# A change to a kernel

A Trainium2 kernel in Tile. Each change is traced through the code before it is run; then its result is given, and at the end why.

## The inputs

The reference program's inputs, by name, type and shape:

~~~text
L0_attn_x: float32 [4, 512, 512]
L0_attn_W_DQ: float32 [128, 512]
L0_attn_W_UQ: float32 [2048, 128]
L0_attn_W_QR: float32 [1024, 128]
L0_attn_W_DKV: float32 [128, 512]
L0_attn_W_UK: float32 [2048, 128]
L0_attn_W_UV: float32 [2048, 128]
L0_attn_W_KR: float32 [64, 512]
L0_attn_W_O: float32 [512, 2048]
L0_ffn_W1: float32 [7, 512, 512]
L0_ffn_Wg: float32 [7, 512, 512]
L0_ffn_W2: float32 [7, 512, 512]
L0_ffn_Ws1: float32 [512, 512]
L0_ffn_Wsg: float32 [512, 512]
L0_ffn_Ws2: float32 [512, 512]
L0_ffn_gate_w: float32 [512, 7]
L0_ffn_gate_b: float32 [7]
L0_ffn_biases: float32 [7]
~~~

## The kernel

This version passes the check below. Parts that the changes do not touch are left out, as marked.

~~~python
import math
from contextlib import ExitStack, nullcontext
import concourse.bass as bass
import concourse.tile as tile
from concourse import mybir
from concourse.bass import ts
from concourse.masks import make_identity, make_upper_triangular
from concourse._compat import with_exitstack
F32 = mybir.dt.float32
BF16 = mybir.dt.bfloat16
I32 = mybir.dt.int32
AF = mybir.ActivationFunctionType
ALU = mybir.AluOpType
AX = mybir.AxisListType
PSUM = bass.MemoryType.PSUM
P = 128
B, S, D = 4, 512, 512
NT = B * S
NTT = NT // P
TPB = S // P
DC = D // P
H, DH, DHR, LAT = 16, 128, 64, 128
NPAIR = H // 2
NE, TOPK, FF = 7, 3, 512
# ... lines 25 to 31 stand in the diff
QK_SCALE = 1.0 / math.sqrt(DH + DHR)
PT_W = [S - kc * P for kc in range(TPB)]
@with_exitstack
def kernel_body(
    ctx: ExitStack,
    tc: tile.TileContext,
# ... lines 38 to 58 left out
):
    nc = tc.nc
    keep = tc.keep_in_program_order
    x_f = x.rearrange("b s d -> (b s) d")
    out_f = out.rearrange("b s d -> (b s) d")
    const = ctx.enter_context(tc.tile_pool(name="const", bufs=1))
# ... lines 65 to 74 left out
    acc = const.tile([P, NTT, D], F32, tag="acc", name="acc")
    xnT = const.tile([P, DC, NT], F32, tag="xnT", name="xnT")
    dram = ctx.enter_context(tc.tile_pool(name="dram", bufs=1, space=bass.MemoryType.DRAM))
    xn_d = dram.tile([NT * 4, D // 4], F32, tag="xn_d", name="xn_d")
    y_d = dram.tile([NBLK * P, D], F32, tag="y_d", name="y_d")
    m_d = dram.tile([H // 4, 7, P, D], F32, tag="m_d", name="m_d")
    pos_i = const.tile([P, NTT, TOPK], I32, tag="pos_i", name="pos_i")
    wk = const.tile([P, NTT, TOPK], F32, tag="wk", name="wk")
    idx_i = const.tile([P, 4, NBLK], I32, tag="idx_i", name="idx_i")
    es_i = const.tile([P, NUNIT], I32, tag="es_i", name="es_i")
    used_i = const.tile([P, 1], I32, tag="used_i", name="used_i")
    moe = ctx.enter_context(ExitStack())
    wb = moe.enter_context(tc.tile_pool(name="wb", bufs=1, side="right"))
    sw = moe.enter_context(tc.tile_pool(name="sw", bufs=1, side="right"))
    fps = moe.enter_context(tc.tile_pool(name="fps", bufs=2, space=PSUM))
    wbuf = [wb.tile([P, DC, D], F32, tag=f"w{i}", name=f"w{i}") for i in range(3)]
    wsum = [
        [wb.tile([P, 2, D // 2], F32, tag=f"f{i}_{k}", name=f"f{i}_{k}") for k in range(3)]
        for i in range(3)
    ]
# ... lines 95 to 102 stand in the diff
            for f in range(FC):
                for c in range(DC):
                    keep(
                        nc.tensor.matmul(
                            ps[:, ts(f, P)],
                            wt[:, c, ts(f, P)],
                            x_of(c),
                            start=(c == 0),
                            stop=(c == DC - 1),
                        )
                    )
            if ps is hp:
# ... lines 115 to 121 stand in the diff
        for f in range(FC):
            fix(
                nc.tensor.matmul(
                    yp, at_t[:, f, :], w[2][:, f, :], start=(f == 0), stop=(f == FC - 1)
                )
            )
        return yp
    def behind(eng):
        there = reversed(nc.cur_bb.bb.instructions)
        prev = next((i for i in there if i.engine == eng.engine), None)
        return tc.issue_after(prev) if prev is not None else nullcontext()
    def gather(blk, q):
        s, t = divmod(blk, TPB)
        if q == 0:
            xs[blk] = sw.tile([P, 4, P], F32, tag="xs", name=f"xs_{blk}", bufs=4)
        with behind(nc.gpsimd):
            nc.gpsimd.indirect_dma_start(
                out=xs[blk][:, q, :],
                out_offset=None,
                in_=xn_d[:, :],
                in_offset=bass.IndirectOffsetOnAxis(ap=idx_i[:, q, blk : blk + 1], axis=0),
                bounds_check=NT * 4 - 1,
            )
    xs, xT = {}, {}
# ... lines 146 to 152 stand in the diff
    BANK = (0, 1, 2, 0, 2, 0, 0)
    def first_factors(add, sub, a11, a12, a21, a22, s1, s2, s4, s3):
        add(s1, a21, a22)
        sub(s2, s1, a11)
        sub(s4, a12, s2)
        sub(s3, a11, a21)
        return a11, a12, s4, a22, s1, s2, s3
    def second_factors(sub, b11, b12, b21, b22, t1, t2, t4, t3):
        sub(t1, b12, b11)
        sub(t2, b22, t1)
        sub(t4, b21, t2)
        sub(t3, b22, b12)
        return b11, b21, b22, t4, t1, t2, t3
    def seven(a, b, banks, then, fix=lambda ins: None):
        used = set()
        for p in ORDER:
            k = BANK[p]
            for t in range(2):
                for j in range(2):
                    fix(
                        nc.tensor.matmul(
# ... lines 174 to 176 left out
                            start=(k not in used),
# ... lines 178 to 181 left out
                    used.add(k)
            then(p)
    last = [None]
    def load_in(dst, src):
        with tc.issue_after(last[0]) if last[0] is not None else nullcontext():
            last[0] = nc.sync.dma_start(dst, src).ins
    def load_unit(s, i, n):
        with tc.issue_after(last[0]) if last[0] is not None else nullcontext():
            e = nc.sync.value_load(es_i[0:1, s : s + 1], min_val=0, max_val=NE - 1)
            mine = (w1, wg, w2)[i][bass.ds(e, 1), :, :].rearrange("o d f -> (o d) f")
            last[0] = nc.sync.dma_start(wbuf[i][:, :, half[n]], rows(mine)[:, :, half[n]]).ins
    def turn4(dst, src, halves=False):
        for q in range(4):
            for r in range(4):
                to = dst[ts(r, 32), :, ts(q, 32)]
                if halves:
                    to = dst[ts(r, 32), :, ts(q // 2, 64)]
                    to = to.rearrange("f c (r i) -> f c i r", r=2)[:, :, ts(q % 2, 16), :]
                yield lambda to=to, q=q, r=r: keep(
                    nc.vector.transpose(to, src[ts(q, 32), :, ts(r, 32)])
                )
    V, G = nc.vector, nc.gpsimd
    def block(t):
# ... lines 205 to 210 left out
    def banks_of(tag, name):
        ps = []
        for k, t in enumerate((tag, tag, "tp")):
            ps.append(block(fps.tile([P, S], F32, tag=t, name=f"{name}_{k}")))
        return ps
    def product(name, tag, a, w, done, hooks):
        banks = banks_of(tag, name)
        def kept(i, k):
            t = sw.tile([P, D], F32, tag="v", name=f"v{i}_{name}", bufs=5)
            keep(nc.scalar.copy(block(t), banks[k]))
            return block(t)
        copies = {0: (1, 0), 5: (2, 0), 4: (5, 2), 6: (3, 0)}
        sums = {1: 1, 2: 2, 3: 0}
        def then(p):
# ... lines 225 to 228 left out
            if p in hooks:
                hooks[p]()
        seven(a, w, banks, then, keep)
    def product_h(name, at, a, w, hooks={}, fix=lambda ins: None, more=G):
        (c11, c12), (c21, c22) = blocks(at)
        v = {}
        def silu(*blocks):
            for c in blocks:
                keep(nc.scalar.activation(c, c, AF.Silu))
        def done(i, src):
# ... lines 239 to 247 stand in the diff
            elif i == -3:
                silu(c12, c22)
                keep(nc.scalar.activation(c21, src, AF.Silu))
        product(f"h{name}", "h", a, w, done, hooks)
    def product_g(name, at, a, w, hooks={}, fix=lambda ins: None, more=G):
        (c11, c12), (c21, c22) = blocks(at)
        v = {}
        def done(i, src):
            v[i] = src
            if i == -1:
                fix(V.tensor_add(v[1], src, v[1]))
                fix(V.tensor_mul(c11, c11, v[1]))
            elif i == -2:
                fix(V.tensor_add(v[2], src, v[2]))
                fix(V.tensor_mul(c12, c12, v[2]))
            elif i == -3:
                fix(V.tensor_mul(c21, src, c21))
            elif i == 3:
                fix(more.tensor_add(v[3], v[3], v[5]))
                fix(more.tensor_mul(c22, c22, v[3]))
        product(f"g{name}", "g", a, w, done, hooks)
        x = [block(sw.tile([P, S], F32, tag=f"as{i}", name=f"as{i}_{name}")) for i in (1, 2, 4)]
        return first_factors(
            lambda *t: fix(V.tensor_add(*t)),
            lambda *t: fix(V.tensor_sub(*t)),
            c11, c21, c12, c22, *x, c12,
        )
    def act_tile(name):
        return sw.tile([P, FC, S], F32, tag="at", name=f"at_{name}")
    def feature_factors(i, add, sub):
        (a11, a21), (a12, a22) = blocks(wbuf[i])
        return first_factors(add, sub, a11, a12, a21, a22, *wsum[i], a21)
    def weight_factors(sub):
        (b11, b12), (b21, b22) = blocks(wbuf[2])
# ... lines 282 to 288 stand in the diff
        def sub(*t):
            todo.append(lambda: keep(eng.tensor_sub(*t)))
        return add, sub
    def do(n):
        for op in todo[:n]:
            op()
        del todo[:n]
    def unit_work(s, k, hi):
        n = s + 1
        g = n if k < 14 else n + 1
        if s >= 0 or k >= 14:
            i = rows_of.get(g, 0)
            if k in GATHER and g < hi and i < 4 * TPB:
                gather(g * TPB + i // 4, i % 4)
                rows_of[g] = i + 1
        if k in (0, 2, 3, 4):
            if k == 0:
                fac["g"] = feature_factors(1, *later(V))
            do(1)
        if k in (5, 6, 7):
            if k == 5:
                fac["y"] = weight_factors(later(V)[1])
            do(2 if k == 6 else 1)
# ... lines 312 to 318 stand in the diff
            if k in (14, 15, 16, 17):
                turn(n * TPB + k - 14)
# ... lines 321 to 329 stand in the diff
    def unit_hooks(s, stage, hi, work):
        def hook(i):
            return lambda: work(s, 7 * stage + i, hi)
        return {p: hook(i) for i, p in enumerate(ORDER)}
    with tc.tile_pool(name="rt", bufs=1) as rt, tc.tile_pool(name="fwork", bufs=2) as fw:
        gw = rt.tile([P, DC, GE], F32, tag="gw", name="gw")
        gb = rt.tile([P, NE], F32, tag="gb", name="gb")
        eb = rt.tile([P, NE], F32, tag="eb", name="eb")
        def load_x(g):
            keep(nc.sync.dma_start(acc[:, g, :], x_f[ts(g, P), :]))
        def center(mv, rs, t):
            return mv[:, t, 0:1], rs[:, t : t + 1], ALU.subtract, ALU.mult
        def norm(g0, n):
            return scaled(g0, n, *statistics(g0, n))
        def statistics(g0, n):
            mv = fw.tile([P, n, 2], F32, tag=f"mv{n}", name=f"mv_{g0}")
            for t in range(n):
                st = fw.tile([P, 6], F32, tag="st", name=f"st_{g0}_{t}")
                keep(nc.vector.bn_stats(st, acc[:, g0 + t, :]))
                keep(nc.vector.bn_aggr(mv[:, t, :], st))
            ve = fw.tile([P, n], F32, tag=f"ve{n}", name=f"ve_{g0}")
            keep(nc.vector.tensor_scalar_add(ve, mv[:, :, 1], LN_EPS))
            sd = fw.tile([P, n], F32, tag=f"sd{n}", name=f"sd_{g0}")
            keep(nc.scalar.activation(sd, ve, AF.Sqrt))
            return mv, ve, sd
        def scaled(g0, n, mv, ve, sd):
            r0 = fw.tile([P, n], F32, tag=f"r0{n}", name=f"r0_{g0}")
            keep(nc.vector.reciprocal(r0, sd))
            nt = fw.tile([P, n], F32, tag=f"nt{n}", name=f"nt_{g0}")
            keep(nc.vector.tensor_mul(nt, r0, r0))
            keep(nc.vector.tensor_mul(nt, nt, ve))
            keep(nc.vector.tensor_scalar(nt, nt, -0.5, 1.5, ALU.mult, ALU.add))
            rs = fw.tile([P, n], F32, tag=f"rs{n}", name=f"rs_{g0}")
            keep(nc.vector.tensor_mul(rs, r0, nt))
            out = []
            for t in range(n):
                g = g0 + t
                if n == 1 or t % 2 == 0:
                    xp = fw.tile([P, 4, DC, 32], F32, tag="xp", name=f"xp_{g}")
                else:
                    xp = sw.tile([P, DC, P], F32, tag="xs", name=f"xp_{g}", bufs=4)
                    xp = xp.rearrange("p a (c j) -> p a c j", c=DC)
                if n == 1:
                    xn = sw.tile([P, D], F32, tag=("as1", "as2", "as4", "xt0")[g], name=f"xn_{g}")
                    keep(nc.vector.tensor_scalar(xn, acc[:, g, :], *center(mv, rs, t)))
                    nc.gpsimd.tensor_copy(xp, xn.rearrange("p (c a j) -> p a c j", c=DC, a=4))
                    out.append(xn)
                else:
                    src = acc[:, g, :].rearrange("p (c a j) -> p a c j", c=DC, a=4)
                    keep(nc.vector.tensor_scalar(xp, src, *center(mv, rs, t)))
                to = xn_d.rearrange("(n a) f -> n (a f)", a=4)[ts(g, P), :]
                keep(nc.sync.dma_start(to, xp.rearrange("p a c j -> p (a c j)")))
            if n == 1:
                return out[0]
            tag = "at" if g0 // n == 2 else "x"
            xq = sw.tile([P, DC, S], F32, tag=tag, name=f"xq_{g0}")
# ... lines 386 to 391 left out
        def turn_batch(b, xq):
            for t in range(TPB):
                to = xnT[:, :, ts(b * TPB + t, P)].rearrange("p c (q i) -> p q c i", q=4)
                src = xq[:, ts(t, 4), :].rearrange("p q (c j) -> p q c j", c=DC)
                keep(nc.vector.transpose(to, src))
        def turn_x(g, xn):
            tp = fps.tile([P, DC, P], F32, tag="tp", name=f"xt_{g}")
# ... lines 399 to 404 stand in the diff
                for b in range(B):
                    keep(
                        nc.tensor.matmul(
                            lgT_ps[ts(b, GE), :],
                            gw[:, c, :],
                            xnT[:, c, ts(b, S)],
                            start=(c == 0),
                            stop=(c == DC - 1),
                        )
                    )
            lgT = rt.tile([P, S], F32, tag="lgT", name="lgT")
# ... lines 416 to 420 left out
            full = [P, NTT, NE]
            def t3(tag, dt=F32):
                return rt.tile(full, dt, tag=tag, name=tag)
            def t2(tag):
                return rt.tile([P, NTT], F32, tag=tag, name=tag)
            def over_e(a):
                return a[:, :, None].to_broadcast(full)
            def over_g(a):
                return a[:, None, :].to_broadcast(full)
            pr = t3("pr")
            nc.vector.tensor_tensor(
                pr.rearrange("p (b t) e -> p b t e", b=B),
                lg.rearrange("p t (b e) -> p b t e", b=B)[:, :, :, :NE],
                gb[:, None, None, :].to_broadcast([P, B, TPB, NE]),
                ALU.add,
            )
            mx = t2("mx")
            nc.vector.tensor_reduce(mx, pr, AX.X, ALU.max)
            nc.vector.tensor_tensor(pr, pr, over_e(mx), ALU.subtract)
# ... lines 440 to 442 left out
            nc.vector.tensor_reduce(sm, pr, AX.X, ALU.add)
            nc.vector.reciprocal(sm, sm)
            nc.vector.tensor_tensor(pr, pr, over_e(sm), ALU.mult)
            bp = t3("bp")
            nc.vector.tensor_tensor(bp, pr, over_g(eb), ALU.add)
            before = rt.tile([P, NTT, NE, NE], F32, tag="before", name="before")
            nc.vector.memset(before, 0.0)
            for j in range(NE):
                for lo, hi, op in ((0, j, ALU.is_gt), (j + 1, NE, ALU.is_ge)):
                    if lo < hi:
                        nc.vector.tensor_tensor(
                            before[:, :, lo:hi, j],
                            bp[:, :, j : j + 1].to_broadcast([P, NTT, hi - lo]),
                            bp[:, :, lo:hi],
                            op,
                        )
            sel = t3("sel")
            nc.vector.tensor_reduce(sel, before, AX.X, ALU.add)
            nc.vector.tensor_scalar(sel, sel, TOPK - 0.5, None, ALU.is_lt)
            we = t3("we")
            nc.vector.tensor_mul(we, pr, sel)
            nc.vector.tensor_reduce(sm, we, AX.X, ALU.add)
            nc.vector.reciprocal(sm, sm)
            nc.vector.tensor_tensor(we, we, over_e(sm), ALU.mult)
            inc = [sel, t3("inc0"), t3("inc1")]
# ... lines 468 to 473 left out
            sel_b, exc_b = t3("sel_b", BF16), t3("exc_b", BF16)
            nc.vector.tensor_copy(sel_b, sel)
            nc.vector.tensor_sub(exc_b, src, sel)
            all_b = rt.tile([P, NE], BF16, tag="all_b", name="all_b")
            nc.vector.tensor_copy(all_b, src[:, NTT - 1, :])
            yield
            ps = fps.tile([P, NTT, NE], F32, tag="tp", name="pos_ps")
            keep(nc.tensor.matmul(ps, below_b, sel_b, start=True, stop=False))
# ... lines 482 to 493 stand in the diff
            first = rt.tile([P, NE + 1], F32, tag="first", name="first")
# ... lines 495 to 515 stand in the diff
                nc.vector.tensor_add(
                    nth[:, :, e : e + 1], nth[:, :, e - 1 : e], sel[:, :, e - 1 : e]
                )
            posk = rt.tile([P, NTT, TOPK], F32, tag="posk", name="posk")
            mk, tk = t3("mk"), t3("tk")
            for k in range(TOPK):
                nc.vector.scalar_tensor_tensor(mk, nth, float(k), sel, ALU.is_equal, ALU.mult)
                nc.vector.tensor_mul(tk, mk, pos)
                nc.vector.tensor_reduce(posk[:, :, k], tk, AX.X, ALU.add)
# ... lines 525 to 530 stand in the diff
            nc.vector.tensor_scalar(ri, pos_i, P - 1, None, ALU.bitwise_and)
            nc.vector.tensor_scalar(si, pos_i, 7, None, ALU.logical_shift_right)
            rf = rt.tile(pick, F32, tag="rf", name="rf")
            sf = rt.tile(pick, F32, tag="sf", name="sf")
            nc.vector.tensor_copy(rf, ri)
            nc.vector.tensor_copy(sf, si)
            tok = None
            for q in range(4):
                gs = slice(q * TPB, (q + 1) * TPB)
                oh = [P, TPB, TOPK, P]
                ohr = fw.tile(oh, BF16, tag="ohr", name=f"ohr_{q}", bufs=1)
                nc.vector.tensor_tensor(
                    ohr,
                    row_n[:, None, None, :].to_broadcast(oh),
                    rf[:, gs, :, None].to_broadcast(oh),
                    ALU.is_equal,
                )
                os_ = [P, TPB, TOPK, NBLK]
                ohs = fw.tile([P, TPB, TOPK, 2, NBLK], BF16, tag="ohs", name=f"ohs_{q}", bufs=1)
                eq = fw.tile(os_, F32, tag="eq", name=f"eq_{q}", bufs=1)
                nc.vector.tensor_tensor(
                    eq,
                    blk_n[:, None, None, :].to_broadcast(os_),
                    sf[:, gs, :, None].to_broadcast(os_),
                    ALU.is_equal,
                )
                nc.vector.tensor_scalar(ohs[:, :, :, 0, :], eq, part_n[:, 0:1], None, ALU.mult)
                nc.vector.tensor_tensor(
                    ohs[:, :, :, 1, :],
                    eq,
                    row_n[:, gs, None, None].to_broadcast(os_),
                    ALU.mult,
                )
                yield
                if tok is None:
                    tok = fps.tile([P, 2, NBLK], F32, tag="tp", name="tok_ps")
                for t in range(TPB):
                    for k in range(TOPK):
                        keep(
                            nc.tensor.matmul(
# ... lines 571 to 574 left out
                                stop=(q == t == 3 and k == TOPK - 1),
                            )
                        )
            tg = rt.tile([P, NBLK], F32, tag="tg", name="tg")
            nc.vector.tensor_scalar(tg, tok[:, 1, :], float(P), None, ALU.mult)
            nc.vector.tensor_tensor(tg, tg, tok[:, 0, :], ALU.add)
# ... lines 581 to 583 left out
            yield
            tq = fps.tile([P, 4, NBLK], F32, tag="tp", name="tq")
            for q in range(4):
                keep(nc.tensor.matmul(tq[:, q, :], row_of[:, q, :, :], tg, start=True, stop=True))
            nc.vector.tensor_scalar(idx_i, tq, 4.0, quarter_n[:, 0:1], ALU.mult, ALU.add)
# ... lines 589 to 595 stand in the diff
        def tokens(b):
            (b11, b12), (b21, b22) = blocks(xnT[:, :, ts(b, S)])
            x, ops = [], []
            def place(i):
                t = sw if i < 3 else fw
                x.append(block(t.tile([P, S], F32, tag=f"xt{i}", name=f"xt{i}_{b}", bufs=1)))
                return x[-1]
            def sub(*t):
                keep(V.tensor_sub(*t))
            t1, t2 = place(0), place(1)
            sub(t1, b12, b11)
            sub(t2, b22, t1)
            yield
            t3 = place(3)
            sub(t3, b22, b12)
            yield
            t4 = place(2)
            sub(t4, b21, t2)
            yield b11, b21, b22, t4, t1, t2, t3
# ... lines 615 to 617 left out
        def product_y(b, a, w, hooks={}, fix=lambda ins: None):
# ... lines 619 to 621 left out
            to = {1: c(0, 0), -1: c(0, 0), 2: c(0, 1), -2: c(0, 1)}
            to.update({5: c(1, 1), 3: c(1, 1), -3: c(1, 0)})
            def done(i, src):
                eng = G if i > 0 else V
                fix(eng.tensor_add(to[i], src, to[i]))
            product(f"ys{b}", "y", a, w, done, hooks)
        def load(dst, src):
            keep(nc.sync.dma_start(dst, src))
        load_x(0)
        load(shared[0], rows(ws1))
        load_x(1)
        load(shared[1], rows(wsg))
        load_x(2)
        load_x(3)
        load(shared[2], rows(ws2))
# ... lines 637 to 641 left out
        below_b = rt.tile([P, P], BF16, tag="below_b", name="below_b")
        make_upper_triangular(nc, below_b, 1.0, diag=False)
        ones_b = rt.tile([P, P], BF16, tag="ones_b", name="ones_b")
        nc.gpsimd.memset(ones_b, 1.0)
        row_n = rt.tile([P, P], F32, tag="row_n", name="row_n")
        blk_n = rt.tile([P, NBLK], F32, tag="blk_n", name="blk_n")
        by512 = rt.tile([P, B], F32, tag="by512", name="by512")
        part_n = rt.tile([P, 1], F32, tag="part_n", name="part_n")
        for t, n, step, mul in (
# ... lines 651 to 657 stand in the diff
        quarter_n = rt.tile([P, 1], F32, tag="quarter_n", name="quarter_n")
        row_of = rt.tile([P, 4, 4, 32], F32, tag="row_of", name="row_of")
        for q in range(4):
            nc.gpsimd.tensor_copy(
                row_of[:, q, :, :], ident[:, None, ts(q, 32)].to_broadcast([P, 4, 32])
            )
        none = rt.tile([P, P], F32, tag="none", name="none")
        nc.gpsimd.memset(none, 0.0)
        nc.gpsimd.memset(gw, 0.0)
        tiles = {0: norm(0, 1)}
        turn_x(0, tiles[0])
        tiles[1] = norm(1, 1)
        def between_0():
            tiles[2] = norm(2, 1)
            turn_x(1, tiles[1])
            tiles[3] = norm(3, 1)
            for g in range(2 * TPB, NTT):
                load_x(g)
            load(gw[:, :, :NE], gate_w.rearrange("(c p) e -> p c e", p=P))
            load(gb, gate_b[None, :].to_broadcast([P, NE]))
            load(eb, biases[None, :].to_broadcast([P, NE]))
        def between():
# ... lines 680 to 686 left out
        at, xq = None, {}
        for t in range(TPB):
            nxt = shared_in(t, between if t else between_0)
            if at is not None:
                shared_out(t - 1, at, keep)
            at = nxt
# ... lines 693 to 699 left out
        fs_h = feature_factors(0, gadd, gsub)
        x_of = parts_of(1)
        x_of()
        x_of()
        x1 = x_of()
        xq[3] = scaled(3 * TPB, TPB, *stats[3])
        turn_batch(2, xq.pop(2))
        last_tile = lambda: shared_out(TPB - 1, at, keep)
        at_1 = act_tile("s1")
        product_h("s1", at_1, fs_h, x1, {5: last_tile})
        fs_g = feature_factors(1, gadd, gsub)
        fs_y = weight_factors(gsub)
        turn_batch(3, xq.pop(3))
        for s in range(SURE, NUNIT):
            to = y_d[ts(s, S), :].rearrange("(t p) (c f) -> p t c f", p=P, f=P)
            for t in range(TPB):
                load(to[:, t], none[:, None, :].to_broadcast([P, FC, P]))
        x_of = parts_of(2)
        def route_and_sums():
            route()
            x_of()
        as_1 = product_g("s1", at_1, fs_g, x1, {4: route_and_sums, 6: x_of})
        x2 = x_of()
        route()
        at_2 = fw.tile([P, FC, S], F32, tag="at2", name="at_s2", bufs=1)
        product_h("s2", at_2, fs_h, x2, {4: route})
        product_y(1, as_1, fs_y, {4: route})
        x_of = parts_of(3)
        as_2 = product_g("s2", at_2, fs_g, x2, {4: x_of, 6: x_of})
        x3 = x_of()
        at_3 = act_tile("s3")
        product_h("s3", at_3, fs_h, x3, {0: route, 2: route})
        load_unit(0, 0, 0)
        load_unit(0, 0, 1)
        route()
        wanted = [(t, q) for t in range(TPB) for q in range(4)]
        def gathers(n):
            for t, q in wanted[:n]:
                gather(t, q)
            del wanted[:n]
        def first_gathers():
            route()
# ... lines 742 to 754 stand in the diff
    dqT = aw.tile([P, DC, LAT], F32, tag="dqT", name="dqT")
    dkvT = aw.tile([P, DC, LAT], F32, tag="dkvT", name="dkvT")
    krT = aw.tile([P, DC, P], F32, tag="krT", name="krT")
    qrT = aw.tile([P, NPAIR, P], F32, tag="qrT", name="qrT")
    a_h = aw.tile([P, H, LAT], F32, tag="a_h", name="a_h")
    stage = ExitStack()
    sg = stage.enter_context(tc.tile_pool(name="stage", bufs=1))
    def unit_out(s, a, w, hooks):
        def to(t, n):
            at = (s * TPB + 2 * t) * P
            return y_d[at : at + 2 * P, half[n]].rearrange("(j p) f -> p j f", p=P)
        v = {}
        def done(i, src):
            v[i] = src
            if i == -1:
                keep(V.tensor_add(v[1], src, v[1]))
                load_in(to(0, 0), v[1])
            elif i == 3:
                keep(V.tensor_add(v[3], v[3], v[5]))
                load_in(to(1, 1), v[3])
            elif i == -2:
                keep(V.tensor_add(v[2], src, v[2]))
                load_in(to(0, 1), v[2])
            elif i == -3:
                t = block(sw.tile([P, D], F32, tag="v", name=f"v4_r{s}", bufs=5))
                keep(nc.scalar.copy(t, src))
                load_in(to(1, 0), t)
        product(f"yr{s}", "y", a, w, done, hooks)
    def quarters(name, n=4):
        t = sg.tile([P, DC, n, 32], F32, tag="in", name=f"in_{name}", bufs=2)
        return t, [t[ts(a, 32)] for a in range(4)]
    def nothing():
        pass
    def turn_quarters(dst, t):
        to = dst.rearrange("p c (q i) -> p (c q) i", q=4)
        turned = lambda: keep(nc.vector.transpose(to, t.rearrange("p c q j -> p (c q) j")))
        return [nothing] * 15 + [turned]
    def turn_halves(dst, t):
        steps, n = [], t.shape[2]
        for q in range(4):
            to = dst[:, :, ts(q // 2, 64)].rearrange("f c (r i) -> f c i r", r=2)
            to = to[:, :, ts(q % 2, 16), :]
            steps.append(lambda to=to, q=q: keep(nc.vector.transpose(to, t[:, :, q % n, :])))
        return [nothing] * 12 + steps
    def piece_down(name, src, dst):
        def load():
            n = src.shape[0] // 32
            t, parts = quarters(name, n)
            of = src.rearrange("(q i) (c f) -> i c q f", i=32, c=DC)
            for a, part in enumerate(parts):
                load_in(part, of[:, :, :, ts(a, 32)])
            return t
        def first(t):
            return (turn_quarters if src.shape[0] == P else turn_halves)(dst, t)
        return load, first, None
    def piece_qr(q):
        def load():
            t, parts = quarters(f"qr{q}")
            for a, part in enumerate(parts):
                src = w_qr[q * 4 * P : (q + 1) * 4 * P, ts(a, 32)]
                load_in(
                    part.rearrange("i c q j -> i (c q) j"),
                    src.rearrange("(n i) j -> i n j", i=32),
                )
            return t
        def first(t):
# ... lines 821 to 824 left out
    def piece_a(q):
        def load():
            t = [sg.tile([P, 4, LAT], F32, tag=f"a{i}", name=f"in_a{q}_{i}") for i in range(2)]
            for i, src in enumerate((w_uq, w_uk)):
                load_in(t[i], four(src, q))
            return t
# ... lines 831 to 841 left out
    def piece_m(h):
        def load():
            if h % 4 == 0:
                uv[h // 4] = sg.tile([P, 4, LAT], F32, tag="uv", name=f"uv_{h // 4}", bufs=2)
                load_in(uv[h // 4], four(w_uv, h // 4))
            t, parts = quarters(f"m{h}")
            for a, part in enumerate(parts):
                src = w_o[:, h * DH + 32 * a : h * DH + 32 * a + 32]
                load_in(
                    part.rearrange("i c q j -> i (c q) j"),
                    src.rearrange("(n i) j -> i n j", i=32),
                )
            return t
        def first(t):
# ... lines 856 to 870 left out
        (b11, b12), (b21, b22) = ([m[:, :, half[n]] for n in range(2)] for m in (m0, m1))
# ... lines 872 to 874 left out
        of = second_factors(sub, b11, b12, b21, b22, *t, b12)
# ... lines 876 to 890 left out
    for k, (_, first, second) in enumerate(pieces):
# ... lines 892 to 903 left out
    def project(b, psum):
# ... lines 905 to 922 left out
        ps = []
# ... lines 924 to 958 left out
    def rotary_query(i, ps):
# ... lines 960 to 964 left out
        def copy():
            keep(nc.scalar.copy(raw, ps))
# ... lines 967 to 969 left out
    def query(i, j, ps):
# ... lines 971 to 974 left out
        def copy():
            keep(nc.scalar.copy(qc, ps))
        return copy
    def first_queries():
        copy, turn = rotary_query(0, fps.tile([P, S], F32, tag="tp", name="pq_r"))
        copy()
# ... lines 981 to 989 left out
    def attention_work(s):
        nonlocal hw
        if s == late:
            stage.close()
            hw = ctx.enter_context(tc.tile_pool(name="hw", bufs=2))
            for name, src in (("cosT", rope_c), ("sinT", rope_s)):
                tables.append(hw.tile([P, S], F32, tag=name, name=name, bufs=1))
# ... lines 997 to 1015 left out
    def work(s, k, hi):
        unit_work(s, k, hi)
        if k in QUARTER:
            attention_steps(4 * s + QUARTER[k])
        if k - 1 in QUARTER:
            attention_work(4 * s + QUARTER[k - 1])
        for step in steps[: POPS[k]]:
            step()
        del steps[: POPS[k]]
# ... lines 1025 to 1051 stand in the diff
    ps_s = ctx.enter_context(tc.tile_pool(name="ps_s", bufs=1, space=PSUM))
    ps_p = ctx.enter_context(tc.tile_pool(name="ps_p", bufs=3, space=PSUM))
    def psum(name):
        return ps_p.tile([P, S], F32, tag="pj", name=name)
    PT = {(0, 0): 0, (1, 0): S, (0, 2): 2 * S, (1, 2): 2 * S + 2 * P}
    PT.update({(0, 1): 3 * S, (0, 3): 3 * S + 3 * P, (1, 1): 4 * S, (1, 3): 4 * S + 3 * P})
# ... lines 1058 to 1092 left out
    def weights(i, bank, then, behind):
        pt = ap.tile([P, 5 * S], F32, tag="pt", name=f"pt_{i}")
        def clip(to, src):
            keep(nc.vector.tensor_scalar(to, src, CLIP, -CLIP, ALU.min, ALU.max))
        def exp(t):
            keep(nc.scalar.activation(t, t, AF.Exp, scale=QK_SCALE))
        def mask(t, at, k=1, step=P):
# ... lines 1100 to 1170 left out
        for j, ps in enumerate((bank("a1"), psum, psum, psum)):
# ... lines 1172 to 1176 left out
    def divide(q):
# ... lines 1178 to 1183 left out
        def add(*t):
# ... lines 1185 to 1196 left out
    def project_out(q, between=None, first_added=None):
# ... lines 1198 to 1208 left out
        def add(block, v):
# ... lines 1210 to 1212 left out
        def store(t, cols):
            if hp == NPAIR - 2:
                g = b * TPB + 2 * t
                to = out_f[g * P : (g + 2) * P, cols].rearrange("(t p) f -> p t f", p=P)
# ... lines 1217 to 1270 left out
    for i in range(n):
        more = i + 1 < n
        even = i % 2 == 0
        q = i // 2 - 1
        held = scores(i)
# ... lines 1276 to 1350 left out
~~~

## The check

Each version is built for the chip and then run in the instruction-level simulator with its race detector on. The run must end, and the outputs must be finite and agree with the reference within bounds. A version can fail by a data race, a semaphore race, a deadlock, NaN or inf, wrong values, a read of memory that it has not written, or a refusal by the build. The simulator fills memory that was never written with NaN and refuses most reads of bytes that still belong to an earlier tile. Tile gives a tile its slot at its first write; tiles of one tag take their slots in the order in which the code first writes them, while other ready work may be reordered; a deadlock over slots is found when the kernel is built.

## Change 1, to the kernel above

~~~diff
--- before.py
+++ after.py
@@ -25,7 +25,7 @@
 FC = FF // P
 NUNIT = (NT * TOPK + NE * (S - 1)) // S
 NBLK = NUNIT * TPB
-SURE = NT * TOPK // S + 1
+SURE = NT * TOPK // S
 GE = 32
 LN_EPS = 1e-5
 CLIP = 80.0
@@ -95,8 +95,7 @@
     half = [slice(0, S // 2), slice(S // 2, S)]
     def rows(src):
         return src.rearrange("(c p) f -> p c f", p=P)
-    def ffn_in(fw, name, w, x_of, between):
-        at = fw.tile([P, FC, P], F32, tag="at1", name=f"at_{name}")
+    def ffn_in(at, name, w, x_of, between):
         hp = fps.tile([P, S], F32, tag="h", name=f"h_{name}")
         gp = fps.tile([P, S], F32, tag="g", name=f"g_{name}")
         for ps, wt in ((hp, w[0]), (gp, w[1])):
@@ -115,7 +114,8 @@
                 between()
         sl = sw.tile([P, S], F32, tag="v", name=f"sl_{name}", bufs=5)
         keep(nc.scalar.activation(sl, hp, AF.Silu))
-        keep(nc.vector.tensor_mul(at.rearrange("p c n -> p (c n)"), gp, sl))
+        cols = [t.rearrange("p (c n) -> p c n", c=FC) for t in (gp, sl)]
+        keep(nc.vector.tensor_mul(at, *cols))
         return at
     def ffn_out(name, at_t, w, fix=lambda ins: None):
         yp = fps.tile([P, D], F32, tag="y", name=f"y_{name}")
@@ -146,7 +146,7 @@
     def turn(blk):
         s, t = divmod(blk, TPB)
         if t == 0:
-            xT[s] = sw.tile([P, DC, S], F32, tag="x", name=f"xT_{s}")
+            xT[s] = sw.tile([P, DC, S], F32, tag="x", name=f"xT_{s}") if s <= SURE else xT[SURE]
         to = xT[s][:, :, ts(t, P)].rearrange("p c (q i) -> p q c i", q=4)
         keep(nc.vector.transpose(to, xs.pop(blk).rearrange("p q (c j) -> p q c j", c=DC)))
     ORDER = (0, 1, 5, 4, 6, 2, 3)
@@ -239,9 +239,8 @@
             v[i] = src
             if i == -1:
                 fix(V.tensor_add(c11, src, v[1]))
-            elif i == 2:
+            elif i == 3:
                 silu(c11)
-            elif i == 3:
                 fix(more.tensor_add(c22, v[3], v[5]))
             elif i == -2:
                 fix(V.tensor_add(c12, src, v[2]))
@@ -282,7 +281,7 @@
         return second_factors(sub, b11, b12, b21, b22, *wsum[2], b12)
     GATHER = (*range(10), *range(15, 21))
     fac, todo = {}, []
-    rows_of = {}
+    rows_of, x_sums = {}, []
     def later(eng):
         def add(*t):
             todo.append(lambda: keep(eng.tensor_add(*t)))
@@ -312,7 +311,7 @@
         if n < hi:
             if k % 7 in (1, 6) and (s >= 0 or k >= 14):
                 load_unit(n, k // 7, int(k % 7 == 6))
-            if k in (9, 10, 11):
+            if k in (9, 10, 11) and n != SURE:
                 if k == 9:
                     fac["h"] = feature_factors(0, *later(V))
                 do(2 if k == 10 else 1)
@@ -321,9 +320,12 @@
             if k in (18, 19, 20):
                 if k == 18:
                     (b11, b12), (b21, b22) = blocks(xT[n])
-                    t = [sw.tile([P, S], F32, tag=f"xt{i}", name=f"xt{i}_r{n}") for i in range(3)]
+                    if n <= SURE:
+                        x_sums[:] = [
+                            sw.tile([P, S], F32, tag=f"xt{i}", name=f"xt{i}_r{n}") for i in range(3)
+                        ]
                     fac["x"] = second_factors(
-                        later(V)[1], b11, b12, b21, b22, *map(block, t), b12
+                        later(V)[1], b11, b12, b21, b22, *map(block, x_sums), b12
                     )
                 do(2 if k == 18 else 1)
         assert not todo or k not in (4, 7, 11, 20)
@@ -399,6 +401,43 @@
             for c in range(DC):
                 keep(nc.tensor.transpose(tp[:, c, :], xn[:, ts(c, P)], ident))
             keep(nc.scalar.copy(xnT[:, :, ts(g, P)], tp))
+        def expert_of_unit(first, left, unit):
+            per = [P, NUNIT, NE]
+            cmp = rt.tile(per, F32, tag="cmp", name="cmp")
+            es = rt.tile([P, 2, NUNIT], F32, tag="es", name="es")
+            u = blk_n[:, :NUNIT]
+            nc.vector.tensor_tensor(
+                cmp,
+                u[:, :, None].to_broadcast(per),
+                first[:, None, 1:].to_broadcast(per),
+                ALU.is_ge,
+            )
+            nc.vector.tensor_reduce(es[:, 0, :], cmp, AX.X, ALU.add)
+            full = rt.tile([P, NUNIT], F32, tag="full", name="full")
+            nc.vector.tensor_scalar(full, u, first[:, NE : NE + 1], None, ALU.is_lt)
+            nc.vector.tensor_mul(full, full, es[:, 0, :])
+            nc.vector.tensor_tensor(
+                cmp,
+                u[:, :, None].to_broadcast(per),
+                unit[:, None, :].to_broadcast(per),
+                ALU.is_equal,
+            )
+            nc.vector.tensor_tensor(
+                cmp, cmp, blk_n[:, None, :NE].to_broadcast(per), ALU.mult
+            )
+            nc.vector.tensor_reduce(es[:, 1, :], cmp, AX.X, ALU.add)
+            nc.vector.tensor_add(es[:, 1, :], es[:, 1, :], full)
+            nc.vector.tensor_copy(es_i, es[:, 1, :])
+            any_ = rt.tile([P, 2, NE], F32, tag="any", name="any")
+            nc.vector.tensor_scalar(any_[:, 0, :], left, float(P), None, ALU.is_gt)
+            nc.vector.tensor_scalar(any_[:, 1, :], left, 0.0, None, ALU.is_gt)
+            n_any = rt.tile([P, 2], F32, tag="n_any", name="n_any")
+            nc.vector.tensor_reduce(n_any, any_, AX.X, ALU.add)
+            nc.vector.tensor_scalar(n_any[:, 1:2], n_any[:, 1:2], -1.0, None, ALU.add)
+            most = rt.tile([P, 1], F32, tag="most", name="most")
+            nc.vector.tensor_reduce(most, n_any, AX.X, ALU.max)
+            nc.vector.tensor_add(most, most, first[:, NE : NE + 1])
+            nc.vector.tensor_copy(used_i, most)
         def routing():
             lgT_ps = fps.tile([P, S], F32, tag="tp", name="lgT_ps")
             for c in range(DC):
@@ -482,12 +521,14 @@
             keep(nc.tensor.matmul(ps, ones_b, exc_b, start=False, stop=True))
             tot = fps.tile([P, NE], F32, tag="g", name="tot_ps")
             keep(nc.tensor.matmul(tot, ones_b, all_b, start=True, stop=True))
+            tot_s = rt.tile([P, NE], F32, tag="tot_s", name="tot_s")
+            nc.vector.tensor_copy(tot_s, tot)
             big = rt.tile([P, NE, B], F32, tag="big", name="big")
             nc.vector.tensor_tensor(
                 big,
-                tot[:, :, None].to_broadcast([P, NE, B]),
+                tot_s[:, :, None].to_broadcast([P, NE, B]),
                 by512[:, None, :].to_broadcast([P, NE, B]),
-                ALU.is_gt,
+                ALU.is_ge,
             )
             ns = rt.tile([P, NE], F32, tag="ns", name="ns")
             nc.vector.tensor_reduce(ns, big, AX.X, ALU.add)
@@ -495,21 +536,32 @@
             nc.vector.memset(first[:, 0:1], 0.0)
             for e in range(NE):
                 nc.vector.tensor_add(first[:, e + 1 : e + 2], first[:, e : e + 1], ns[:, e : e + 1])
-            cmp = rt.tile([P, NUNIT, NE - 1], F32, tag="cmp", name="cmp")
+            left = rt.tile([P, NE], F32, tag="left", name="left")
+            nc.vector.scalar_tensor_tensor(left, ns, -float(S), tot_s, ALU.mult, ALU.add)
+            key = rt.tile([P, NE], F32, tag="key", name="key")
+            nc.vector.scalar_tensor_tensor(key, left, 8.0, blk_n[:, :NE], ALU.mult, ALU.subtract)
+            more = rt.tile([P, NE, NE], F32, tag="more", name="more")
             nc.vector.tensor_tensor(
-                cmp,
-                blk_n[:, :NUNIT, None].to_broadcast([P, NUNIT, NE - 1]),
-                first[:, None, 1:NE].to_broadcast([P, NUNIT, NE - 1]),
-                ALU.is_ge,
-            )
-            es = rt.tile([P, NUNIT], F32, tag="es", name="es")
-            nc.vector.tensor_reduce(es, cmp, AX.X, ALU.add)
-            nc.vector.tensor_copy(es_i, es)
-            nc.vector.tensor_copy(used_i, first[:, NE : NE + 1])
-            off = rt.tile([P, NE], F32, tag="off", name="off")
-            nc.vector.tensor_scalar(off, first[:, :NE], float(S), None, ALU.mult)
-            pos = t3("pos")
-            nc.vector.tensor_tensor(pos, ps, off[:, None, :].to_broadcast(full), ALU.add)
+                more,
+                key[:, None, :].to_broadcast([P, NE, NE]),
+                key[:, :, None].to_broadcast([P, NE, NE]),
+                ALU.is_gt,
+            )
+            unit = rt.tile([P, NE], F32, tag="unit", name="unit")
+            nc.vector.tensor_reduce(unit, more, AX.X, ALU.add)
+            nc.vector.tensor_scalar(unit, unit, first[:, NE : NE + 1], None, ALU.add)
+            off = rt.tile([P, 3, NE], F32, tag="off", name="off")
+            nc.vector.tensor_scalar(off[:, 0, :], first[:, :NE], float(S), None, ALU.mult)
+            nc.vector.tensor_scalar(off[:, 1, :], ns, float(S), None, ALU.mult)
+            nc.vector.tensor_add(off[:, 2, :], off[:, 0, :], off[:, 1, :])
+            nc.vector.scalar_tensor_tensor(
+                off[:, 2, :], unit, float(S), off[:, 2, :], ALU.mult, ALU.subtract
+            )
+            pos, move = t3("pos"), t3("move")
+            nc.vector.tensor_tensor(move, ps, over_g(off[:, 1, :]), ALU.is_ge)
+            nc.vector.tensor_tensor(move, move, over_g(off[:, 2, :]), ALU.mult)
+            nc.vector.tensor_tensor(pos, ps, over_g(off[:, 0, :]), ALU.add)
+            nc.vector.tensor_add(pos, pos, move)
             nth = t3("nth")
             nc.vector.memset(nth[:, :, 0:1], 0.0)
             for e in range(1, NE):
@@ -525,6 +577,7 @@
                 nc.vector.tensor_mul(tk, mk, we)
                 nc.vector.tensor_reduce(wk[:, :, k], tk, AX.X, ALU.add)
             nc.vector.tensor_copy(pos_i, posk)
+            expert_of_unit(first, left, unit)
             pick = [P, NTT, TOPK]
             ri = rt.tile(pick, I32, tag="ri", name="ri")
             si = rt.tile(pick, I32, tag="si", name="si")
@@ -589,7 +642,8 @@
             yield
         shared = wbuf
         def shared_in(g, between):
-            return ffn_in(fw, f"s{g}", shared, lambda c: xnT[:, c, ts(g, P)], between)
+            at = fw.tile([P, FC, P], F32, tag="at1", name=f"at_s{g}")
+            return ffn_in(at, f"s{g}", shared, lambda c: xnT[:, c, ts(g, P)], between)
         def shared_out(g, at, fix=lambda ins: None):
             yp = ffn_out(f"s{g}", at, shared, fix)
             fix(nc.vector.tensor_add(acc[:, g, :], yp, acc[:, g, :]))
@@ -651,7 +705,7 @@
             (row_n, P, 1, 0), (blk_n, NBLK, 1, 0), (by512, B, S, 0), (part_n, 1, 1, 1)
         ):
             nc.gpsimd.iota(
-                t, pattern=[[step, n]], base=0, channel_multiplier=mul,
+                t, pattern=[[step, n]], base=S if t is by512 else 0, channel_multiplier=mul,
                 allow_small_or_imprecise_dtypes=True,
             )
         quarter_i = rt.tile([P, 1], I32, tag="quarter_i", name="quarter_i")
@@ -742,13 +796,13 @@
             gathers(2)
         one, two = (lambda n=n: gathers(n) for n in (1, 2))
         product_y(2, as_2, fs_y, {5: route, 4: first_gathers, 6: one, 2: one, 3: one})
-        used = nc.values_load(used_i[0:1, 0:1], min_val=NT * TOPK // S, max_val=NUNIT)
+        used = nc.values_load(used_i[0:1, 0:1], min_val=SURE - 1, max_val=NUNIT)
         as_3 = product_g("s3", at_3, fs_g, x3, {0: two, 1: one, 5: two, 4: one, 6: two, 2: one, 3: two}, keep, V)
         load_unit(0, 1, 0)
         load_unit(0, 1, 1)
         for k in (9, 10, 11):
-            unit_work(-1, k, SURE)
-        hooks = unit_hooks(-1, 2, SURE, unit_work)
+            unit_work(-1, k, SURE + 1)
+        hooks = unit_hooks(-1, 2, SURE + 1, unit_work)
         product_y(B - 1, as_3, fs_y, hooks, keep)
         assert not wanted
     aw = ctx.enter_context(tc.tile_pool(name="aw", bufs=1))
@@ -1025,27 +1079,31 @@
         for step in w_steps[:1]:
             step()
         del w_steps[:1]
-    def run(lo, hi, work):
+    def run(lo, hi, known, work):
         for s in range(lo, hi):
             at = act_tile(f"r{s}")
-            product_h(f"r{s}", at, fac["h"], fac["x"], unit_hooks(s, 0, hi, work), keep, V)
-            a = product_g(f"r{s}", at, fac["g"], fac["x"], unit_hooks(s, 1, hi, work), keep, V)
-            unit_out(s, a, fac["y"], unit_hooks(s, 2, hi, work))
+            product_h(f"r{s}", at, fac["h"], fac["x"], unit_hooks(s, 0, known, work), keep, V)
+            a = product_g(f"r{s}", at, fac["g"], fac["x"], unit_hooks(s, 1, known, work), keep, V)
+            unit_out(s, a, fac["y"], unit_hooks(s, 2, known, work))
     hw, tables = None, []
     assert late + 5 < 4 * SURE
-    run(0, SURE, work)
+    run(0, SURE, SURE + 1, work)
     assert not steps and not w_steps
-    with tc.If(used > SURE):
+    with tc.If(used < SURE + 1) as few:
+        at = act_tile("few").rearrange("p c (t f) -> p t c f", t=TPB)[:, 0]
+        at = ffn_in(at, "few", wbuf, lambda c: xT[SURE][:, c, :P], nothing)
+        y = sw.tile([P, D], F32, tag="v", name="y_few", bufs=5)
+        keep(nc.scalar.copy(y, ffn_out("few", at, wbuf, keep)))
+        nc.sync.dma_start(y_d[ts(SURE * TPB, P), :], y)
+    with few.Else():
         last[0] = None
         xs.clear()
-        for k in (0, 1, 2):
-            load_unit(SURE, k // 2, k % 2)
-        for i in range(4 * TPB):
-            gather(SURE * TPB + i // 4, i % 4)
-        rows_of[SURE] = 4 * TPB
-        for k in (9, 10, 11, *range(13, 21)):
-            unit_work(SURE - 1, k, NUNIT)
-        run(SURE, NUNIT, unit_work)
+        fac["h"] = feature_factors(0, *later(V))
+        do(4)
+        for i in range(6):
+            gather((SURE + 1) * TPB + i // 4, i % 4)
+        rows_of[SURE + 1] = 6
+        run(SURE, NUNIT, NUNIT, unit_work)
     moe.close()
     ap = ctx.enter_context(tc.tile_pool(name="ap", bufs=2))
     mw = ctx.enter_context(tc.tile_pool(name="mw", bufs=1))
~~~

### Trace

1. Hunks, in order.
   - `SURE` goes from 13 to 12 (2048*3//512). NUNIT = (6144+3577)//512 = 18 and NBLK = 72 stay.
   - `ffn_in` takes `at` from the caller and multiplies through `[P, FC, P]` views.
   - `turn` reuses `xT[SURE]` past unit 12 (tag x).
   - In `product_h`, `silu(c11)` moves from i == 2 to i == 3.
   - `x_sums` keeps the xt0..xt2 tiles. The h factors are skipped for n == SURE.
   - `expert_of_unit` is new (cmp, es, full, any, n_any, most; it writes es_i and used_i).
   - Routing uses floors, remainders, ranks and `move`; `by512` gets base 512.
   - `shared_in` allocates at1.
   - `used` gets min_val 11, and the hi bounds become SURE + 1.
   - `run` takes `known`; the tail becomes If/Else, with a 128-row branch.

2. Is the unit numbering right? by512 is now 512, 1024, 1536, 2048, and with `ALU.is_ge` ns = floor(tot/512), since tot is at most 2048. `left` is 0..511. `key = 8*left - e` is at most 4088 and distinct for e in 0..6, so the ranks in `unit` are a permutation, shifted by first[NE]. For rank r in an expert: below ns*512, pos = r + first*512; otherwise `move` adds unit*512 - first*512 - ns*512, giving unit*512 + r - ns*512. All are exact in fp32. With six lefts of 85 and one of 2, full is 11 and the last unit is 17, inside NUNIT.

3. es: for u < full, the count of first[e+1] <= u gives the expert; the mask `full` zeroes the rest. For u >= full, the equality picks the single expert with that unit. Experts with left 0 rank last and may land on an unused unit, still with an index in 0..6, inside `max_val=NE - 1`. An unmatched unit gets 0. So every value_load is in range.

4. used = full + max(#left>128, #left>0 - 1). Can it fall below 11? full + #left>0 is at least 12, so the second term gives at least 11. With all lefts 0, full is 12 and the maximum is 0, so 12. Its largest value is 11 + 6 = 17. The bounds hold. If used <= 12, there are at most 13 units and unit 12 holds at most 128 rows, because the remainders are sorted in descending order. The 128-row branch therefore covers unit 12 completely.

5. New operands. `tot` goes to `tot_s` before the tensor-tensor uses. `move` and `pos` each read one PSUM input (`ps`) and one SBUF input, so the limit in the Trainium skill of one PSUM tensor input per VectorE instruction holds. Reductions are F32. first, left and unit are written before `expert_of_unit` is called; blk_n is written by the iota ahead. es_i and used_i are written in the segment that wrote them before, with no printed yield between, so they precede `load_unit(0, 0, 0)` and `values_load`.

6. The silu move. `copies` and `sums` give the done order 1, -1, 2, 5, 3, -2, -3. c11 is written at -1 and activated at 3; c22 is written at 3 and activated at -3; c12 is written at -2 and activated at -3. Each block is activated once, after its write. product_g reads c11 later, so the order change costs no value.

7. Which state do the weights have in the few branch? At s = 11, n = 12 < 13: `load_unit(12, 0, ·)` runs at k = 1 and 6, w1 of the pair at 8 and 13, w2 at 15 and 20. feature_factors would overwrite a21 of wbuf[0], but `n != SURE` skips it. wbuf[1] is folded at k = 0 and wbuf[2] at k = 5 of the unit itself, so unit 12's copies are raw. `ffn_in(..., wbuf, ...)` gets raw weights.

8. Is xT[12] raw? At k = 18 the call passes `b12` as t3, so b12 is overwritten. `blocks` is left out, but its uses (`(b11, b12), (b21, b22)` here, `(a11, a21), (a12, a22)` for transposed weights, and the `half[n]` lists over `(m0, m1)`) make b12 the first two chunks at columns 256..511. The branch reads `xT[SURE][:, c, :P]`, columns 0..127. They are intact.

9. Gathers for unit 12: at s = 10, k 15..20 has g = 12 < 13, six; at s = 11, k 0..9, ten; 16 in all. Turns come at k 14..17 and pop all four. At s = 11, k 15..20 has g = 13, which is not < 13, so none. Else then issues six by hand and sets rows_of[13] = 6; at s = 12, k 0..9 adds ten. For unit 17, n+1 = 18 stops at hi. The count is complete.

10. Else, arithmetic state. todo is empty after k = 20 (2+1+1). feature_factors queues four ops and `do(4)` drains them. fac["x"] was set at s = 11. Unit 13's turns rewrite xT[12] at k 14..17, after product_g's last read of x in stage 1; Tile tracks that WAR on one tile. x_sums is treated the same way. Tag x, bufs 1, then needs no new slot inside the branch.

11. Few branch shapes. act_tile is [P, 4, 512]; `p c (t f) -> p t c f` then `[:, 0]` gives [P, 4, 128]. `cols` are [P, 4, 128], gp in PSUM and sl in SBUF. PSUM groups follow one another in a bank: a later start clears bits, but finished columns keep their data. `yp` goes by ScalarE to SBUF, then by DMA to y_d rows 6144..6271, row 48*128+p being column p of xT. Zero fill covers `range(SURE, NUNIT)`, so unit 12's other rows and units 13..17 are written; the WAW on y_d is tracked.

12. Could slots lock across If and Else? New tiles at, v, h, g, y in each branch replace tiles whose last readers precede the branch or sit inside it. xT, x_sums and wbuf are first written outside. No slot is awaited that a later instruction in the same branch must free. How Else restores the waits is Tile's own matter; the documented form `with cmp.Else()` directly follows its If.

13. One unit fewer hosts the attention work: 48 quarters instead of 52. `assert late + 5 < 4 * SURE` and `assert not steps and not w_steps` decide this at build. `late`, POPS and the step lists are left out, so it stays open.

14. Space in rt grows by about 1.1 KB per partition (move 448, more 196, cmp +72, es +72, full 72, off +56, the rest small). The total cannot be formed from the printed lines.

15. Weighing. No printed line gives a fault. The riskiest access is the few branch's read of xT[SURE] after its factors were formed, closed by `:P` lying outside b12; next is wbuf[0], closed by `n != SURE`. What remains is a refusal by the build, by the unseen step counts or by space. The forecast is a pass.

Verdict before the run: it passes the check (chance of passing: 77 in 100).

### Result

The version passed the check. It also gave the right result on a Trainium2 chip.

## Why change 1 passed

A near version deadlocked:

~~~text
DeadlockException: Deadlock detected!
Tile xs_56_5566 (needed by I-5569, InstDMACopy from kernel.py::138) is waiting for a slot of tag 'xs' of pool 'sw' (bufs=4); all of that tag's slots are held by xs_52_5345, xs_53_5358, xs_54_5403, xs_55_5446.
Tile xT_13_5558 (needed by I-5559, InstStreamTranspose from kernel.py::151) is waiting for a slot of tag 'x' of pool 'sw' (bufs=1); all of that tag's slots are held by xT_12_5223.
If the tiles on a line above must be live at the same time, raise bufs= for their tag or give some of them another tag.
  line 1396, in kernel: with _tile.TileContext(nc) as tc:
~~~

From that version to this one:

~~~diff
--- before.py
+++ after.py
@@ -147,5 +147,5 @@
         s, t = divmod(blk, TPB)
         if t == 0:
-            xT[s] = sw.tile([P, DC, S], F32, tag="x", name=f"xT_{s}")
+            xT[s] = sw.tile([P, DC, S], F32, tag="x", name=f"xT_{s}") if s <= SURE else xT[SURE]
         to = xT[s][:, :, ts(t, P)].rearrange("p c (q i) -> p q c i", q=4)
         keep(nc.vector.transpose(to, xs.pop(blk).rearrange("p q (c j) -> p q c j", c=DC)))
@@ -282,5 +282,5 @@
     GATHER = (*range(10), *range(15, 21))
     fac, todo = {}, []
-    rows_of = {}
+    rows_of, x_sums = {}, []
     def later(eng):
         def add(*t):
@@ -321,7 +321,10 @@
                 if k == 18:
                     (b11, b12), (b21, b22) = blocks(xT[n])
-                    t = [sw.tile([P, S], F32, tag=f"xt{i}", name=f"xt{i}_r{n}") for i in range(3)]
+                    if n <= SURE:
+                        x_sums[:] = [
+                            sw.tile([P, S], F32, tag=f"xt{i}", name=f"xt{i}_r{n}") for i in range(3)
+                        ]
                     fac["x"] = second_factors(
-                        later(V)[1], b11, b12, b21, b22, *map(block, t), b12
+                        later(V)[1], b11, b12, b21, b22, *map(block, x_sums), b12
                     )
                 do(2 if k == 18 else 1)
@@ -713,4 +716,6 @@
                 row_of[:, q, :, :], ident[:, None, ts(q, 32)].to_broadcast([P, 4, 32])
             )
+        none = rt.tile([P, P], F32, tag="none", name="none")
+        nc.gpsimd.memset(none, 0.0)
         nc.gpsimd.memset(gw, 0.0)
         tiles = {0: norm(0, 1)}
@@ -760,4 +765,8 @@
         fs_y = weight_factors(gsub)
         turn_batch(3, xq.pop(3))
+        for s in range(SURE, NUNIT):
+            to = y_d[ts(s, S), :].rearrange("(t p) (c f) -> p t c f", p=P, f=P)
+            for t in range(TPB):
+                load(to[:, t], none[:, None, :].to_broadcast([P, FC, P]))
         x_of = parts_of(2)
         def route_and_sums():
~~~

The change was easiest to break at tag `x` of pool `sw`, which has one slot. `xT[12]` is first written ahead of `tc.If(used < SURE + 1)`. The few branch reads it through `xT[SURE][:, c, :P]`, and the first unit of `few.Else()` reads it through `fac["x"]`. The near version made a new tile for unit 13 inside the Else.

The message says that xT_13, needed by the transpose I-5559, waits for the slot that xT_12 holds. The rule is the builder's, as the message shows it: a tile gets a slot only when the holder is released. Likely xT_12 could not be released within the Else, since both branches use it; the message does not give that reason.

The first line of the message, on tag `xs`, follows from this. xs_52 to xs_55 are unit 13's four blocks, and they stay held while unit 13's transposes wait. So xs_56, the first block of unit 14, finds no slot.

`if s <= SURE else xT[SURE]` keeps this right: units 13 to 17 rewrite the same tile, so no new slot of tag `x` is asked for in the branch. `x_sums`, kept under `if n <= SURE`, does the same for xt0 to xt2. That part alone was not run, and the message does not name those tags.

The trace in hindsight. The forecast was right. Step 10 decided it: tag x "needs no new slot inside the branch". Step 12 asked the slot question and noted that `xT` and `x_sums` are first written outside.

Step 7 is false in "w1 of the pair at 8 and 13": index 1 of `(w1, wg, w2)` is wg, so wg is loaded there. The conclusion about raw weights stands.

Step 6's done order and step 8's reading of `blocks` rested partly on left-out lines. Step 13's asserts and step 14's space were left open; the build settles that both hold. Recounting step 14 gives 1096 bytes, as it said.

To carry over. When work moves into a conditional branch, check each tag with a single slot: if its holder was written before the branch and is still read inside it, a new tile of that tag in the branch may find no slot, while rewriting the same tile asks for none.
